# A change to a kernel

A Trainium2 kernel in raw Bass. Each change is traced through the code before it is run; then its result is given, and at the end why.

## The inputs

The reference program's inputs, by name, type and shape:

~~~text
L0_attn_x: float32 [2, 1024, 128]
L0_attn_Wq: float32 [6, 128, 128]
L0_attn_bq: float32 [6, 128]
L0_attn_Wk: float32 [6, 128, 128]
L0_attn_bk: float32 [6, 128]
L0_attn_Wv: float32 [6, 128, 128]
L0_attn_bv: float32 [6, 128]
L0_attn_Wo: float32 [6, 128, 128]
L0_attn_bo: float32 [6, 128]
L0_attn_W1: float32 [6, 128, 512]
L0_attn_b1: float32 [6, 512]
L0_attn_W2: float32 [6, 512, 128]
L0_attn_b2: float32 [6, 128]
L0_attn_ln1_g: float32 [6, 128]
L0_attn_ln1_b: float32 [6, 128]
L0_attn_ln2_g: float32 [6, 128]
L0_attn_ln2_b: float32 [6, 128]
L0_attn_lnf_g: float32 [128]
L0_attn_lnf_b: float32 [128]
L0_ffn_kernel: float32 [128, 128]
L0_ffn_bias: float32 [128]
L0_ffn_a: float32 [128, 16]
L0_ffn_b: float32 [16, 128]
~~~

## The kernel

This version passes the check below. Parts that the changes do not touch are left out, as marked.

~~~python
from contextlib import ExitStack
from itertools import groupby
import concourse.bass as bass
from concourse import mybir
F32 = mybir.dt.float32
F16 = mybir.dt.float16
BF16 = mybir.dt.bfloat16
ALU = mybir.AluOpType
ACT = mybir.ActivationFunctionType
AX_X = mybir.AxisListType.X
P = 128
# ... lines 12 to 18 stand in the diff
TB = T // P
HC = HID // P
KROWS = 101
MSCALE = 256.0
SCALE = float(HD) ** -0.5
# ... lines 24 to 26 left out
def plan_chunks():
# ... lines 28 to 30 left out
    plan, at = [], 0
# ... lines 32 to 35 left out
PLAN = plan_chunks()
CHUNKS = PLAN[-1][0] + 1
# ... lines 38 to 43 left out
def queries(ap, f, bits):
    runs = []
    for free, run in groupby([not (f >> i) & 1 for i in range(bits - 1, -1, -1)] + [True] * 5):
# ... lines 47 to 50 left out
    return v[(slice(None),) + tuple(slice(None) if free else 0 for free, _ in runs)]
def packed(ap, f, bits):
    runs = [len(list(run)) for free, run in
            groupby([not (f >> i) & 1 for i in range(bits - 1, -1, -1)] + [True] * 5) if free]
    names = "abcdefgh"[:len(runs)]
# ... lines 56 to 90 stand in the diff
        def sb(name, shape, dt=F32):
            return ctx.enter_context(nc.sbuf_tensor(name, shape, dt))
# ... lines 93 to 97 left out
        s2 = psum("s2", [P, 2, BANK])
        sums = psum("sums", [P, T])
        work = psum("work", [P, 2, BANK])
        h = sb("h", [P, TILES, D])
        x1 = sb("x1", [P, TILES, D])
        xn = sb("xn", [P, TB, D])
# ... lines 104 to 110 stand in the diff
        kst = sb("kst", [P, 2, T], F16)
        ks = sb("ks", [P, SETS, G, SETS, 32], F16)
        vb = sb("vb", [P, SETS, G, 96], BF16)
        sc = sb("sc", [P, 3, BANK], BF16)
        mrun = sb("mrun", [P, 2, T], BF16)
# ... lines 116 to 124 stand in the diff
        qkv_sb = sb("qkv_sb", [P, 2, 3, D])
        acols_sb = sb("acols_sb", [P, 2, 2])
        wo_sb = sb("wo_sb", [P, D])
        w1_sb = sb("w1_sb", [P, HID])
        w2_sb = sb("w2_sb", [P, HC, D])
        tcols_sb = sb("tcols_sb", [P, 9])
# ... lines 131 to 141 left out
        nm = sb("nm", [P, T])
# ... lines 143 to 176 left out
        q_in, k_in = (q_in0, q_in1, q_in2, q_in3), (k_in0, k_in1, k_in2, k_in3)
        class Work:
            def __init__(self, cur, tail, nxt):
                self.order = work_order(cur is not None, tail is not None, nxt is not None)
            def bank(self, key):
                return work[:, self.order.index(key) % 2, :]
            def claim(self, eng, key):
                i = self.order.index(key)
                if i >= 2:
                    eng.wait_ge(work_free[i % 2], i // 2)
            def filled(self, eng, key):
                eng.wait_ge(work_full, self.order.index(key) + 1)
            def free(self, key):
                return work_free[self.order.index(key) % 2]
# ... lines 191 to 193 left out
        def phases(eng, run):
            def end(n):
                eng.sem_inc(phase_in, 1)
                eng.wait_ge(phase_out, n)
                eng.sem_inc(phase_begun, 1)
# ... lines 199 to 202 left out
            with eng.Fori(0, L - 1) as l:
# ... lines 204 to 206 left out
                end(2 * l + 4)
            run(1, 0, None, None)
            end(2 * L + 1)
            run(None, 1, None, None)
# ... lines 211 to 216 stand in the diff
        for which in ("in", "out"):
            for b in range(B):
                pre_steps += [f"{which}{b}_{s}" for s in ("mv", "rstd", "xn")]
# ... lines 220 to 239 left out
        def value_block(j):
            a, i = divmod(j, 4)
            src = work[32 * a:32 * a + 32, :, :].rearrange("p g (t s i d) -> p (g t) s i d", t=4, s=SETS, i=4)
            def place(part):
                c = 32 * part + HD * i
                return vb[32 * i:32 * i + 32, :, :, c:c + HD].rearrange("p s (t a) d -> p t a s d", a=4)[:, :, a, :, :]
            return src[:, :, :, i, :], place
        block = ctx.enter_context(nc.Block())
        @block.sync
        def _(sp):
            for dst, src in ((fw_sb[:], fw), (fa_sb[:], fa), (fb_sb[0:16, :], fb), (ident_sb[:], ident),
# ... lines 251 to 256 left out
                sp.dma_start(dst, src).then_inc(consts_in, 16)
            sp.dma_start(h[:], x.rearrange("b (t p) d -> p (b t) d", p=P)).then_inc(x_in, 16)
            sp.dma_start(hid[:, 0, :].rearrange("p (t d) -> p t d", t=TB),
                         pos.rearrange("(t p) d -> p t d", p=P)).then_inc(x_in, 16)
            def attn_weights(b, l):
                one = bass.ds(l, 1)
                for i, src in enumerate((wq, wk, wv)):
                    sp.dma_start(qkv_sb[:, b, i, :], src[one, :, :].rearrange("a p n -> (a p) n")).then_inc(attn_w[b], 16)
# ... lines 265 to 279 stand in the diff
                if tail == 0:
                    one = bass.ds(tl, 1)
                    for dst, src in ((tcols_sb[:], tcols), (wo_sb[:], wo), (w1_sb[:], w1)):
                        sp.dma_start(dst, src[one, :, :].rearrange("a p n -> (a p) n")).then_inc(tail_w, 16)
                    sp.dma_start(rows_sb[:].rearrange("p r d -> p (r d)"),
                                 rows[one, :].rearrange("a n -> (a n)").partition_broadcast(P)).then_inc(tail_w, 16)
                    sp.dma_start(w2_sb[:], w2[one, :, :].rearrange("a (c p) n -> p (a c) n", p=P)).then_inc(tail_w, 16)
# ... lines 287 to 292 stand in the diff
                sp.sem_clear(range(S[names[0]].num, S[names[-1]].num + 1))
                sp.sem_inc(phase_out, 1)
# ... lines 295 to 311 left out
            sp.wait_ge(stored, 16 * B)
        @block.tensor
        def _(pe):
            def transposes(b, g, dst):
                for i in range(4):
                    last = pe.transpose(dst[:, i * P:(i + 1) * P], xn[:, 4 * g + i, :], ident_sb[:])
# ... lines 318 to 341 left out
                    prev(pe, f"ln{b}_t{g}")
                    transposes(b, g, work[:, g, :]).then_inc(pre, 1)
# ... lines 344 to 349 stand in the diff
                        pe.wait_ge(ht_ready, 4)
                    for i, kind in enumerate("qk"):
                        for g in range(2):
                            W.claim(pe, (kind, g))
                            pe.matmul(W.bank((kind, g)), qkv_sb[:, nxt, i, :], ht[:, nxt * T + g * BANK:][:, 0:BANK],
                                      start=True, stop=True).then_inc(work_full, 1)
                def values():
                    for g in range(2):
                        W.claim(pe, ("v", g))
                        for i in range(4):
                            mm = pe.matmul(W.bank(("v", g))[:, i * P:(i + 1) * P],
                                           ht[:, nxt * T + (4 * g + i) * P:][:, 0:P], qkv_sb[:, nxt, 2, :],
                                           start=True, stop=True)
                        mm.then_inc(work_full, 1)
                def scores(u, c, dst, nrows, ready):
                    for at, f, q0, n in in_chunk(c):
                        q = qs[0:nrows, u, :]
                        rhs = q[:, q0:q0 + n] if f == 0 else queries(q, f, 5)
                        o = dst[:, at:at + n] if f == 0 else packed(dst[:, at:at + n], f, 5)
                        mm = pe.matmul(o, ks[0:nrows, u, f, :, :].rearrange("p s j -> p (s j)"), rhs,
                                       start=True, stop=True)
# ... lines 371 to 379 stand in the diff
                def second_pass(u, c):
                    n = u * CHUNKS + c
                    if c == 0 and u:
                        pe.wait_ge(ext_done, u)
                    if n >= 2:
                        pe.wait_ge(p_ready, n - 1)
                    scores(u, c, s2[:, c % 2, :], P, s2_ready)
                def weigh(u, c):
                    n = u * CHUNKS + c
                    if c == 0 and u:
                        pe.wait_ge(pv_evac, 2 * u)
# ... lines 391 to 398 stand in the diff
                            if f == 0:
# ... lines 400 to 403 left out
                            for g in range(halves):
                                part = pr[:, g * (cnt // halves):(g + 1) * (cnt // halves)]
# ... lines 406 to 408 left out
                    mm.then_inc(pv_done, 1)
                def turn_max(u):
                    W.claim(pe, ("turn", u))
                    pe.wait_ge(max_step, (first.index(u) + 1) * NMAX)
                    o = W.bank(("turn", u)).bitcast(BF16)
                    for t in range(TB):
                        mm = pe.transpose(o[:, t * P:(t + 1) * P], mrun[:, u % 2, t * P:(t + 1) * P], ident_b[:])
                    mm.then_inc(work_full, 1)
                def extras(u):
                    pe.wait_ge(mx_ready, first.index(u) + 1)
                    W.claim(pe, ("e", u))
                    o = W.bank(("e", u))
                    for t in range(TB):
                        r = slice(96, P) if t < 4 else slice(64, 96)
                        mm = pe.matmul(o[r, (t % 4) * P:(t % 4 + 1) * P], mx[:, t, :], ident_h[:],
                                       start=True, stop=True)
                    mm.then_inc(work_full, 1)
                def max_rows():
                    for g in range(2):
                        W.claim(pe, ("em", g))
                        for i in range(4):
                            t = 4 * g + i
                            mm = pe.matmul(W.bank(("em", g))[:, i * P:(i + 1) * P],
                                           mxe[:, t, :, :, :].rearrange("p s h d -> p (s h d)"), ident_h[:],
                                           start=True, stop=True)
                        mm.then_inc(work_full, 1)
                def masked_sums():
                    pe.wait_ge(y_ready, 1)
                    for g in range(2):
                        W.claim(pe, ("c", g))
                        pe.matmul(W.bank(("c", g)), qkv_sb[:, cur, 2, :], ysub[:, g * BANK:(g + 1) * BANK],
                                  start=True, stop=True).then_inc(work_full, 1)
                def output():
# ... lines 442 to 444 left out
                    for g in range(2):
# ... lines 446 to 450 left out
                        mm.then_inc(work_full, 1)
                def turn(k):
                    pe.wait_ge(xn_ready, k)
# ... lines 454 to 468 stand in the diff
                        W.claim(pe, ("f2", g))
                        for i in range(4):
                            t = 4 * g + i
                            for c in range(HC):
                                mm = pe.matmul(W.bank(("f2", g))[:, i * P:(i + 1) * P],
# ... lines 474 to 522 stand in the diff
                half_ffn("out", b)
        @block.scalar
        def _(act):
# ... lines 526 to 531 stand in the diff
                        for g in range(2):
                            W.filled(act, (kind, g))
                            act.activation(dst[:, 0, g * BANK:(g + 1) * BANK], W.bank((kind, g)), ACT.Identity,
                                           bias=acols_sb[:, nxt, i:i + 1], scale=1.0).then_inc(hi_cast, 1)
                def copy_scores(u, c):
                    n = first.index(u) * CHUNKS + c
                    used = sum(x[-1] for x in in_chunk(c))
# ... lines 539 to 541 left out
                    else:
                        k = first.index(u) * (CHUNKS - 2) + c - 2
                        if k >= 3:
                            act.wait_ge(max_step, max_steps(k - 3))
                        dst = sc[:, k % 3, 0:used]
# ... lines 547 to 557 stand in the diff
                    r = slice(32 * u, 32 * u + 32)
                    act.copy(num[r, cur, :], sums[32:64, :]).then_inc(pv_evac, 1)
                    act.copy(den[r, cur, :], sums[64:96, :]).then_inc(pv_evac, 1)
                def extras(u):
                    W.filled(act, ("e", u))
                    n = first.index(u)
                    act.copy(qs[96:P, u, 0:BANK], W.bank(("e", u))[96:P, :])
                    act.copy(qs[96:P, u, BANK:T], W.bank(("e", u))[64:96, :]).then_inc(ext_done, 1)
                    act.wait_ge(ext_done, n + 1)
                    act.sem_inc(W.free(("e", u)), 1)
                def turned(k):
                    for g in range(2):
                        key = (f"t{k}", g)
                        W.filled(act, key)
                        act.activation(ht[:, tb * T + g * BANK:][:, 0:BANK], W.bank(key), ACT.Identity,
                                       bias=tcols_sb[:, 2 * k + 4:2 * k + 5],
# ... lines 574 to 629 stand in the diff
                        W.freed(act, ("c", g))
# ... lines 631 to 633 left out
        def _(pool):
            steps = [0]
            def done(ins):
                steps[0] += 1
                ins.then_inc(pool_step, 1)
                pool.wait_ge(pool_step, steps[0])
# ... lines 640 to 651 left out
            def run(cur, tb, nxt, nl):
# ... lines 653 to 668 stand in the diff
                        pool.wait_ge(tail_w, 80)
                        done(pool.tensor_tensor(rows_sb[:, 3, :], rows_sb[:, 3, :], rows_sb[:, 1, :], ALU.add))
                    hb = h[:, tb * TB:(tb + 1) * TB, :]
                    done(pool.tensor_tensor(hb, hb, rows_sb[:, 0:1, :].to_broadcast([P, TB, D]), ALU.add))
                    pool.sem_inc(h_ready, 1)
                def norm(k):
                    pool.wait_ge(mv_ready, k + 1)
                    rsqrt(lambda: None, rstd_ready, None)
                def affine(k):
# ... lines 678 to 681 left out
                    pool.sem_inc(h_ready, 1)
                def subset_sums(bit):
                    src = ht[:, cur * T:(cur + 1) * T] if bit == 0 else ysub[:]
# ... lines 685 to 689 left out
                def complements():
                    done(pool.tensor_copy(ylast[:], ysub[:, T - 1:T]))
                    pool.tensor_scalar(ysub[:], ysub[:], -1.0, ylast[:], ALU.mult, ALU.add).then_inc(y_ready, 1)
# ... lines 693 to 726 left out
        def _(dve):
            steps = [0]
            def done(ins):
                steps[0] += 1
                ins.then_inc(dve_step, 1)
                dve.wait_ge(dve_step, steps[0])
# ... lines 733 to 750 left out
            dve.tensor_scalar(qtmp[:, 2:3], work[:, 0, 0:1], 1.0 / 7.0, None, ALU.mult).then_inc(pre, 1)
            after(dve, "scale")
            done(dve.reciprocal(qtmp[:, 3:4], qtmp[:, 2:3]))
            dve.tensor_scalar(weff[:], fw_sb[:], qtmp[:, 3:4], None, ALU.mult).then_inc(pre, 1)
            after(dve, "q_div")
            dve.tensor_scalar(weff[:], weff[:], 12582912.0, None, ALU.add).then_inc(pre, 1)
# ... lines 757 to 760 left out
            dve.tensor_scalar(weff[:], weff[:], qtmp[:, 2:3], None, ALU.mult).then_inc(pre, 1)
# ... lines 762 to 764 left out
            dve.tensor_tensor(weff[:], work[:, 0, 0:D], weff[:], ALU.add).then_inc(pre, 1)
# ... lines 766 to 769 left out
            def turned(name, b):
                for g in range(2):
                    after(dve, f"{name}_t{g}")
                    dve.tensor_copy(ht[:, b * T + g * BANK:][:, 0:BANK], work[:, g, :]).then_inc(pre, 1)
            def half_ffn(which, b):
# ... lines 775 to 778 left out
                for g in range(2):
                    after(dve, f"{which}{b}_f{g}")
                    hg = h[:, b * TB + 4 * g:b * TB + 4 * g + 4, :].rearrange("p t d -> p (t d)")
                    dve.scalar_tensor_tensor(hg, work[:, g, :], 0.5, hg, ALU.mult, ALU.add).then_inc(pre, 1)
                after(dve, f"{which}{b}_fs1")
                dve.tensor_tensor(hb, hb, fbias_sb[:].unsqueeze(1).to_broadcast([P, TB, D]), ALU.add).then_inc(pre, 1)
# ... lines 785 to 804 left out
            dve.sem_inc(pre, 1)
            dve.sem_clear(dve_step)
            def run(cur, tb, nxt, nl):
# ... lines 808 to 813 stand in the diff
                            c = slice(g * BANK, (g + 1) * BANK)
                            dve.wait_ge(hi_cast, 2 * i + g + 1)
                            dve.scalar_tensor_tensor(dst[:, 1, c], W.bank((kind, g)), acols_sb[:, nxt, i:i + 1],
                                                     dst[:, 0, c], ALU.add, ALU.subtract).then_inc(lo_cast, 1)
                            dve.wait_ge(lo_cast, 2 * i + g + 1)
                            dve.sem_inc(W.free((kind, g)), 1)
                def spread_keys(u):
                    dve.wait_ge(k_in[u], 48)
                    for i in range(SETS):
                        ins = dve.tensor_scalar(ks[0:96, u, :, i, :],
                                                kst[0:96, u % 2, :].rearrange("p (g j) -> p g j", g=G),
                                                head_of_row[0:96, i:i + 1], None, ALU.mult)
                    ins.then_inc(stack_ready, 1)
                def running_max(u, c):
                    dve.wait_ge(s1_free, first.index(u) * CHUNKS + c + 1)
                    k = first.index(u) * (CHUNKS - 2) + c - 2
                    n = max_steps(k - 1) if k else 0
                    for at, f, q0, cnt in in_chunk(c):
# ... lines 832 to 834 left out
                        dve.tensor_tensor(m, packed(sc[:, k % 3, at:at + cnt], f, 5), m, ALU.max).then_inc(max_step, 1)
# ... lines 836 to 848 stand in the diff
                    dve.tensor_tensor(num[r, cur, :], sums[0:32, :], num[r, cur, :], ALU.add).then_inc(num_sum, 1)
                def row_max(u):
                    W.filled(dve, ("turn", u))
                    done(dve.tensor_reduce(mt[:], W.bank(("turn", u)).bitcast(BF16).rearrange("p (th j) -> p th j", j=32),
                                           AX_X, ALU.max))
                    dve.sem_inc(W.free(("turn", u)), 1)
                    v = mx[:, :, 5:9]
                    done(dve.scalar_tensor_tensor(v, mt[:].rearrange("p (t h) -> p t h", h=4), -1.0 / MSCALE,
                                                  floor_q.rearrange("p (t h) -> p t h", h=4), ALU.mult, ALU.min))
                    dve.tensor_copy(mxe[:, :, u, :, :], v.unsqueeze(3).to_broadcast([P, TB, 4, HD])).then_inc(mx_ready, 1)
# ... lines 859 to 867 stand in the diff
                        done(dve.reciprocal(den[:, tb, q], den[:, tb, q]))
                    if c == 7:
                        done(dve.tensor_tensor(num[:, tb, :], num[:, tb, :], den[:, tb, :], ALU.mult))
                    if c == 8:
                        if tb == 0:
                            dve.wait_ge(tail_w, 80)
                        dve.tensor_scalar(num[:, tb, :], num[:, tb, :], bv_col, None, ALU.add).then_inc(att_ready, 1)
                def add_stats(k):
                    dve.wait_ge(h_ready, k + 1)
                    for g in range(2):
# ... lines 878 to 880 left out
                        done(dve.tensor_tensor(hg, W.bank(key), hg, ALU.add))
                        dve.sem_inc(W.free(key), 1)
                    tile_stats(tb).then_inc(mv_ready, 1)
# ... lines 884 to 933 stand in the diff
            steps[0] = 0
            for b in range(B):
# ... lines 936 to 940 left out
                dve.tensor_tensor(hb, xn[:], lnf_sb[:, 1:2, :].to_broadcast([P, TB, D]), ALU.add).then_inc(pre, 1)
                after(dve, f"fin{b}_h")
                dve.tensor_tensor(hb, hb, x1[:, b * TB:(b + 1) * TB, :], ALU.add).then_inc(pre, 1)
# ... lines 944 to 997 left out
~~~

## The check

Each version is built for the chip and then run in the instruction-level simulator with its race detector on. The run must end, and the outputs must be finite and agree with the reference within bounds. A version can fail by a data race, a semaphore race, a deadlock, NaN or inf, wrong values, a read of memory that it has not written, or a refusal by the build. The simulator fills memory that was never written with NaN and refuses most reads of bytes that still belong to an earlier tile.

## Change 1, to the kernel above

~~~diff
--- before.py
+++ after.py
@@ -12,7 +12,8 @@
 L, B, T, D, HID, NH = 6, 2, 1024, 128, 512, 16
 HD = D // NH
 SETS = 4
-AHEAD = 2
+AHEAD = 8
+BUFS = 6
 G = 32
 BANK = 512
 TILES = B * T // P
@@ -56,35 +57,82 @@
     return ap.rearrange(f"p ({' '.join(names)}) -> p {' '.join(names)}",
                         **{k: 1 << n for k, n in zip(names, runs)})
 LAG = 2
-AT_RATIO, AT_NORM_1, AT_TURN_1 = (0, 2), (1, 2), (1, 5)
-AT_MLP_2, AT_STATS_2, AT_NORM_2, AT_TURN_2, AT_PROJECT = (2, 3), (2, 6), (2, 9), (2, 12), (3, 1)
+EVAC = 4
+FLOW = [(s, c) for s in (0, 1) for c in range(CHUNKS)]
+MLP_AT = len(FLOW)
+FLOW += [("f1", i) for i in range(2 * HC)]
+FLOW += [(s, c) for s in (2, 3) for c in range(CHUNKS)]
+END_AT = len(FLOW)
+FLOW += [("end", i) for i in range(22)]
+AT_RATIO, AT_OUTPUT, AT_STATS_1 = (0, 2), (0, 12), (0, 14)
+AT_NORM_1, AT_TURN_1 = (1, 2), (1, 5)
+AT_MLP_2, AT_STATS_2, AT_NORM_2, AT_TURN_2 = (2, 3), (2, 6), (2, 9), (2, 12)
+AT_MASKED, AT_PROJECT = (2, 15), (3, 1)
+AT_SPREAD = {2: (0, 5), 3: (1, 5), 0: (3, 6), 1: ("end", 0)}
+START_0 = (3, 8)
+VALUES_AT = 3
 POOL_LO = (4, 9, 14)
-def ahead(u, tail):
-    return AHEAD + 2 * HC if u == 3 and tail else AHEAD
+def at(place):
+    return FLOW.index(place)
+def first_passes(cur, tail, nxt):
+    places = {}
+    if cur:
+        free = [-1] * AHEAD + [i for i in range(END_AT) if tail or FLOW[i][0] != "f1"]
+        for n, x in enumerate((u, c) for u in (1, 2, 3) for c in range(CHUNKS)):
+            places[x] = free[n]
+    if nxt:
+        start = at(START_0) if cur else END_AT
+        for c in range(CHUNKS):
+            places[0, c] = start + c
+    return places
+def products():
+    places = {}
+    for s in range(SETS):
+        for c in range(CHUNKS):
+            i = at((s, c)) + LAG
+            if s:
+                i = max(i, places[s - 1, CHUNKS - 1] + EVAC + c // 2)
+            if places:
+                i = max(i, last)
+            places[s, c] = last = i
+    return places
+def work_uses(cur, tail, nxt):
+    uses = [[] for _ in FLOW]
+    first = first_passes(cur, tail, nxt)
+    if tail:
+        uses[at(AT_OUTPUT)].append("o")
+        uses[at(AT_TURN_1)].append("t1")
+        for i in range(2 * HC):
+            uses[MLP_AT + i].append("f1")
+        uses[at(AT_MLP_2)].append("f2")
+        uses[at(AT_TURN_2)].append("t2")
+    for u in ([1, 2, 3] if cur else []) + ([0] if nxt else []):
+        uses[first[u, CHUNKS - 1] + TURN_LAG].append(("turn", u))
+        uses[first[u, CHUNKS - 1] + EXTRA_LAG].append(("e", u))
+    if cur:
+        uses[at(AT_MASKED)].append("em")
+        uses[at(AT_MASKED)].append("c")
+    if nxt:
+        uses[at(AT_PROJECT)].append("q")
+        uses[at(AT_PROJECT)].append("k")
+        uses[END_AT].append("v")
+    return uses
+TURN_LAG, ROW_LAG, EXTRA_LAG = 2, 4, 6
 def by_pool(s, c):
     return s > 0 and c in POOL_LO
 def lo_count(s, c, pool):
     return sum(by_pool(i, j) == pool for i in range(s + 1) for j in range(CHUNKS) if (i, j) <= (s, c))
 def work_order(cur, tail, nxt):
-    w = []
-    for s in range(SETS):
-        if tail and s == 1:
-            w += [("t1", 0), ("t1", 1)]
-        if tail and s == 2:
-            w += [("f2", 0), ("f2", 1), ("t2", 0), ("t2", 1)]
-        if nxt and s == 3:
-            w += [("q", 0), ("q", 1), ("k", 0), ("k", 1)]
-        if cur and s < SETS - 1:
-            w += [("turn", s + 1), ("e", s + 1)]
-        if cur and s == SETS - 2:
-            w += [("em", 0), ("em", 1), ("c", 0), ("c", 1)]
-        if tail and s == 0:
-            w += [("o", 0), ("o", 1)]
-        if tail and s == 1:
-            w += [("f1", i) for i in range(2 * HC)]
-    if nxt:
-        w += [("v", 0), ("v", 1), ("turn", 0), ("e", 0)]
-    return w
+    order = []
+    for i, place in enumerate(work_uses(cur, tail, nxt)):
+        for use in place:
+            if isinstance(use, tuple):
+                order.append(use)
+            elif use == "f1":
+                order.append((use, i - MLP_AT))
+            else:
+                order += [(use, 0), (use, 1)]
+    return order
 def build(nc, x, wq, wk, wv, wo, w1, w2, acols, tcols, rows, lnf, fw, fbias, fa, fb,
           ident, masks, kextra, qextra, qrows, pos, nmask, out):
     with ExitStack() as ctx:
@@ -104,7 +152,7 @@
         ht = sb("ht", [P, B * T])
         ysub = sb("ysub", [P, T])
         ylast = sb("ylast", [P, 1])
-        csum = sb("csum", [P, B, T])
+        csum = sb("csum", [P, T])
         q_hl = sb("q_hl", [P, 2, T], F16)
         k_hl = sb("k_hl", [P, 2, T], F16)
         qs = sb("qs", [P, SETS, T], F16)
@@ -116,9 +164,9 @@
         mt = sb("mt", [P, 32])
         mx = sb("mx", [P, TB, 32], F16)
         mxe = sb("mxe", [P, TB, SETS, 4, HD], F16)
-        probs = sb("probs", [P, 4, BANK])
-        plo = sb("plo", [P, 4, BANK], BF16)
-        em = sb("em", [P, B, T])
+        probs = sb("probs", [P, BUFS, BANK])
+        plo = sb("plo", [P, BUFS, BANK], BF16)
+        em = sb("em", [P, T])
         num = sb("num", [P, B, T])
         den = sb("den", [P, B, T])
         hid = sb("hid", [P, HC, T])
@@ -211,6 +259,15 @@
             end(2 * L + 2)
         def first_units(cur, nxt):
             return ([1, 2, 3] if cur is not None else []) + ([0] if nxt is not None else [])
+        def stacks(cur, nxt):
+            return ([2, 3] if cur is not None else []) + ([0, 1] if nxt is not None else [])
+        def passes_at(cur, tb, nxt):
+            places = {i: [] for i in range(-1, len(FLOW))}
+            for x, i in first_passes(cur is not None, tb is not None, nxt is not None).items():
+                places[i].append(x)
+            return places
+        weigh_places = products()
+        weigh_at = {i: [x for x, j in weigh_places.items() if j == i] for i in range(len(FLOW))}
         NPRE = {}
         pre_steps = (["amax", "amax_t", "amax_all", "amax_b", "scale", "q_div", "q_round", "q_clip",
                       "w_int4", "fat_t", "fat", "lora", "weff"])
@@ -265,15 +322,13 @@
                 sp.dma_start(acols_sb[:, b, :], acols[one, :, :].rearrange("a p n -> (a p) n")).then_inc(attn_w[b], 16)
             def restack(u, b):
                 r = slice(32 * u, 32 * u + 32)
+                for i, part in enumerate((0, 1, 0)):
+                    sp.dma_start(kst[32 * i:32 * i + 32, u % 2, :], k_hl[r, part, :]).then_inc(k_in[u], 16)
                 for i, part in enumerate((0, 0, 1)):
                     sp.dma_start(qs[32 * i:32 * i + 32, u, :], q_hl[r, part, :]).then_inc(q_in[u], 16)
-                for i, part in enumerate((0, 1, 0)):
-                    sp.dma_start(kst[32 * i:32 * i + 32, u % 2, :], k_hl[r, part, :]).then_inc(k_in[u], 16)
             def run(cur, tail, nxt, nl, tl=None):
                 if cur is not None:
-                    restack(1, cur)
                     restack(2, cur)
-                    sp.wait_ge(stack_ready, 1)
                     restack(3, cur)
                 if nxt is not None:
                     attn_weights(nxt, nl)
@@ -287,6 +342,7 @@
                 if nxt is not None:
                     sp.wait_ge(lo_cast, 4)
                     restack(0, nxt)
+                    restack(1, nxt)
             def clear(n):
                 sp.wait_ge(phase_in, 4 * n)
                 sp.sem_inc(cleared, 1)
@@ -344,6 +400,9 @@
             def run(cur, tb, nxt, nl):
                 W = Work(cur, tb, nxt)
                 first = first_units(cur, nxt)
+                stack = stacks(cur, nxt)
+                passes = passes_at(cur, tb, nxt)
+                uses = work_uses(cur is not None, tb is not None, nxt is not None)
                 def project():
                     pe.wait_ge(attn_w[nxt], 64 * nl + 64)
                     if tb is not None:
@@ -371,9 +430,9 @@
                     mm.then_inc(ready, 1)
                 def first_pass(u, c):
                     n = first.index(u) * CHUNKS + c
-                    if c == 0:
+                    if c == 0 and u != 1:
                         pe.wait_ge(q_in[u], 48)
-                        pe.wait_ge(stack_ready, first.index(u) + 1)
+                        pe.wait_ge(stack_ready, stack.index(u) + 1)
                     if n >= 2:
                         pe.wait_ge(s1_free, n - 1)
                     scores(u, c, s1[:, c % 2, :], KROWS, s1_ready)
@@ -391,8 +450,8 @@
                         pe.wait_ge(num_sum, u)
                     pe.wait_ge(p_ready, n + 1)
                     pe.wait_ge(lo_pool if by_pool(u, c) else lo_dve, lo_count(u, c, by_pool(u, c)))
-                    high = probs[:, n % 4, :].bitcast(BF16).rearrange("p (n two) -> p n two", two=2)[:, :, 1]
-                    for k, weights in enumerate((high, plo[:, n % 4, :])):
+                    high = probs[:, n % BUFS, :].bitcast(BF16).rearrange("p (n two) -> p n two", two=2)[:, :, 1]
+                    for k, weights in enumerate((high, plo[:, n % BUFS, :])):
                         for at, f, q0, cnt in in_chunk(c):
                             pr = weights[:, at:at + cnt]
                             lhs = vb[:, u, f, :]
@@ -454,15 +513,12 @@
                     for g in range(2):
                         W.claim(pe, (f"t{k}", g))
                         transposes(tb, g, W.bank((f"t{k}", g))).then_inc(work_full, 1)
-                def mlp_1():
-                    for i in range(2 * HC):
-                        g, c = divmod(i, HC)
-                        pe.wait_ge(ht_ready, g + 1)
-                        W.claim(pe, ("f1", i))
-                        pe.matmul(W.bank(("f1", i)), w1_sb[:, c * P:(c + 1) * P],
-                                  ht[:, tb * T + g * BANK:][:, 0:BANK], start=True, stop=True).then_inc(work_full, 1)
-                        if cur is not None:
-                            first_pass(3, AHEAD + i)
+                def mlp_1(i):
+                    g, c = divmod(i, HC)
+                    pe.wait_ge(ht_ready, g + 1)
+                    W.claim(pe, ("f1", i))
+                    pe.matmul(W.bank(("f1", i)), w1_sb[:, c * P:(c + 1) * P],
+                              ht[:, tb * T + g * BANK:][:, 0:BANK], start=True, stop=True).then_inc(work_full, 1)
                 def mlp_2():
                     for g in range(2):
                         pe.wait_ge(hid_ready, HC * (g + 1))
@@ -474,49 +530,42 @@
                                                hid[:, c, t * P:(t + 1) * P], w2_sb[:, c, :],
                                                start=(c == 0), stop=(c == HC - 1))
                         mm.then_inc(work_full, 1)
-                if cur is not None:
-                    for c in range(AHEAD):
-                        first_pass(1, c)
-                for s in range(SETS):
-                    for c in range(CHUNKS):
-                        if cur is not None:
-                            second_pass(s, c)
-                            if s + 1 < SETS and c >= ahead(s + 1, tb is not None):
-                                first_pass(s + 1, c)
-                            if c >= LAG:
-                                weigh(s, c - LAG)
-                        if tb is not None:
-                            if (s, c) == AT_TURN_1:
-                                turn(1)
-                            if (s, c) == AT_MLP_2:
-                                mlp_2()
-                            if (s, c) == AT_TURN_2:
-                                turn(2)
-                        if nxt is not None and (s, c) == AT_PROJECT:
+                for u, c in passes[-1]:
+                    first_pass(u, c)
+                for i, place in enumerate(FLOW):
+                    if cur is not None and place[0] in range(SETS):
+                        second_pass(*place)
+                    for u, c in passes[i]:
+                        first_pass(u, c)
+                    if cur is not None:
+                        for u, c in weigh_at[i]:
+                            weigh(u, c)
+                    for use in uses[i]:
+                        if use in [("turn", u) for u in first]:
+                            turn_max(use[1])
+                        if use in [("e", u) for u in first]:
+                            extras(use[1])
+                        if use == "em":
+                            max_rows()
+                        if use == "c":
+                            masked_sums()
+                        if use == "o":
+                            output()
+                        if use == "t1":
+                            turn(1)
+                        if use == "f1":
+                            mlp_1(i - MLP_AT)
+                        if use == "f2":
+                            mlp_2()
+                        if use == "t2":
+                            turn(2)
+                        if use == "q":
                             project()
-                    if cur is not None:
-                        for c in range(CHUNKS - LAG, CHUNKS):
-                            weigh(s, c)
-                        if s + 1 < SETS:
-                            turn_max(s + 1)
-                            if s + 2 < SETS:
-                                for c in range(AHEAD):
-                                    first_pass(s + 2, c)
-                            extras(s + 1)
-                        if s == SETS - 2:
-                            max_rows()
-                            masked_sums()
-                    if tb is not None:
-                        if s == 0:
-                            output()
-                        if s == 1:
-                            mlp_1()
+                        if use == "v":
+                            values()
                 if nxt is not None:
-                    values()
-                    for c in range(CHUNKS):
-                        first_pass(0, c)
-                    turn_max(0)
-                    extras(0)
+                    pe.wait_ge(q_in[1], 48)
+                    pe.wait_ge(stack_ready, len(stack))
             after(pe, "consts")
             phases(pe, run)
             for b in range(B):
@@ -526,6 +575,8 @@
             def run(cur, tb, nxt, nl):
                 W = Work(cur, tb, nxt)
                 first = first_units(cur, nxt)
+                lasts = first_passes(cur is not None, tb is not None, nxt is not None)
+                e_at = {u: lasts[u, CHUNKS - 1] + EXTRA_LAG for u in first}
                 def cast_hi():
                     act.wait_ge(attn_w[nxt], 64 * nl + 64)
                     for i, (kind, dst) in enumerate((("q", q_hl), ("k", k_hl))):
@@ -547,11 +598,11 @@
                     act.copy(dst, s1[:, c % 2, 0:used]).then_inc(s1_free, 1)
                 def exp_scores(u, c):
                     n = u * CHUNKS + c
-                    if n >= 4:
-                        act.wait_ge(pv_done, n - 3)
+                    if n >= BUFS:
+                        act.wait_ge(pv_done, n - BUFS + 1)
                     act.wait_ge(s2_ready, n + 1)
                     used = sum(x[-1] for x in in_chunk(c))
-                    act.activation(probs[:, n % 4, 0:used], s2[:, c % 2, 0:used], ACT.Exp,
+                    act.activation(probs[:, n % BUFS, 0:used], s2[:, c % 2, 0:used], ACT.Exp,
                                    scale=SCALE).then_inc(p_ready, 1)
                 def take_sums(u):
                     act.wait_ge(pv_done, (u + 1) * CHUNKS)
@@ -574,56 +625,57 @@
                                        scale=tcols_sb[:, 2 * k + 3:2 * k + 4]).then_inc(ht_ready, 1)
                         act.wait_ge(ht_ready, 2 * k - 1 + g)
                         act.sem_inc(W.free(key), 1)
-                def gelus():
-                    for i in range(2 * HC):
-                        g, c = divmod(i, HC)
-                        W.filled(act, ("f1", i))
-                        act.activation(hid[:, c, g * BANK:(g + 1) * BANK], W.bank(("f1", i)), ACT.Gelu,
-                                       bias=tcols_sb[:, 1 + c:2 + c], scale=1.0).then_inc(hid_ready, 1)
-                        act.wait_ge(hid_ready, i + 1)
-                        act.sem_inc(W.free(("f1", i)), 1)
+                def gelu(i):
+                    g, c = divmod(i, HC)
+                    W.filled(act, ("f1", i))
+                    act.activation(hid[:, c, g * BANK:(g + 1) * BANK], W.bank(("f1", i)), ACT.Gelu,
+                                   bias=tcols_sb[:, 1 + c:2 + c], scale=1.0).then_inc(hid_ready, 1)
+                    act.wait_ge(hid_ready, i + 1)
+                    act.sem_inc(W.free(("f1", i)), 1)
+                def masked_weights():
+                    for g in range(2):
+                        W.filled(act, ("em", g))
+                        act.activation(em[:, g * BANK:(g + 1) * BANK], W.bank(("em", g)), ACT.Exp,
+                                       scale=SCALE * MSCALE).then_inc(W.free(("em", g)), 1)
+                    for g in range(2):
+                        W.filled(act, ("c", g))
+                        act.copy(csum[:, g * BANK:(g + 1) * BANK], W.bank(("c", g))).then_inc(W.free(("c", g)), 1)
+                def place_values(j):
+                    if j == 0:
+                        W.filled(act, ("v", 1))
                         if cur is not None:
-                            copy_scores(3, AHEAD + i)
-                if cur is not None:
-                    for c in range(AHEAD):
-                        copy_scores(1, c)
-                for s in range(SETS):
-                    for c in range(CHUNKS):
-                        if cur is not None:
-                            exp_scores(s, c)
-                            if s + 1 < SETS and c >= ahead(s + 1, tb is not None):
-                                copy_scores(s + 1, c)
-                        if tb is not None:
-                            if (s, c) == AT_TURN_1:
-                                turned(1)
-                            if (s, c) == AT_TURN_2:
-                                turned(2)
-                        if nxt is not None and (s, c) == AT_PROJECT:
+                            act.wait_ge(pv_done, SETS * CHUNKS)
+                    src, place = value_block(j)
+                    act.copy(place(0), src).then_inc(vb_hi, 1)
+                passes = passes_at(cur, tb, nxt)
+                for u, c in passes[-1]:
+                    copy_scores(u, c)
+                for i, place in enumerate(FLOW):
+                    if cur is not None and place[0] in range(SETS):
+                        exp_scores(*place)
+                    if tb is not None and place[0] == "f1":
+                        gelu(place[1])
+                    for u, c in passes[i]:
+                        copy_scores(u, c)
+                    if cur is not None:
+                        for u in range(SETS):
+                            if i == weigh_places[u, CHUNKS - 1] + 1:
+                                take_sums(u)
+                        if i == at(AT_MASKED) + 1:
+                            masked_weights()
+                    for u in first:
+                        if i == e_at[u] + 1:
+                            extras(u)
+                    if tb is not None:
+                        if place == AT_TURN_1:
+                            turned(1)
+                        if place == AT_TURN_2:
+                            turned(2)
+                    if nxt is not None:
+                        if place == AT_PROJECT:
                             cast_hi()
-                    if cur is not None:
-                        take_sums(s)
-                        if s + 1 < SETS:
-                            if s + 2 < SETS:
-                                for c in range(AHEAD):
-                                    copy_scores(s + 2, c)
-                            extras(s + 1)
-                        if s == SETS - 2:
-                            for g in range(2):
-                                W.filled(act, ("em", g))
-                                act.activation(em[:, cur, g * BANK:(g + 1) * BANK], W.bank(("em", g)), ACT.Exp,
-                                               scale=SCALE * MSCALE).then_inc(W.free(("em", g)), 1)
-                            for g in range(2):
-                                W.filled(act, ("c", g))
-                                act.copy(csum[:, cur, g * BANK:(g + 1) * BANK], W.bank(("c", g))).then_inc(W.free(("c", g)), 1)
-                    if tb is not None and s == 1:
-                        gelus()
-                if nxt is not None:
-                    W.filled(act, ("v", 1))
-                    for c in range(CHUNKS):
-                        copy_scores(0, c)
-                        src, place = value_block(c)
-                        act.copy(place(0), src).then_inc(vb_hi, 1)
-                    extras(0)
+                        if 0 <= i - END_AT - VALUES_AT < CHUNKS:
+                            place_values(i - END_AT - VALUES_AT)
                 if cur is not None:
                     act.wait_ge(pv_evac, 2 * SETS)
                     for g in range(2):
@@ -653,16 +705,16 @@
                 steps[0] = 0
                 def split_weights(u, c):
                     n = u * CHUNKS + c
-                    pool.wait_ge(pv_done, n - 3)
+                    pool.wait_ge(pv_done, n - BUFS + 1)
                     pool.wait_ge(p_ready, n + 1)
                     used = sum(x[-1] for x in in_chunk(c))
-                    w = probs[:, n % 4, 0:used]
+                    w = probs[:, n % BUFS, 0:used]
                     high = w.bitcast(BF16).rearrange("p (n two) -> p n two", two=2)[:, :, 1]
-                    pool.tensor_tensor(plo[:, n % 4, 0:used], w, high, ALU.subtract).then_inc(lo_pool, 1)
+                    pool.tensor_tensor(plo[:, n % BUFS, 0:used], w, high, ALU.subtract).then_inc(lo_pool, 1)
                 def finish_attention():
-                    done(pool.tensor_scalar(em[:, tb, :], em[:, tb, :], 1.0, None, ALU.min))
+                    done(pool.tensor_scalar(em[:], em[:], 1.0, None, ALU.min))
                     pool.sem_inc(em_min, 1)
-                    done(pool.tensor_tensor(hid[:, 0, :], em[:, tb, :], nm[:], ALU.mult))
+                    done(pool.tensor_tensor(hid[:, 0, :], em[:], nm[:], ALU.mult))
                     pool.tensor_tensor(den[:, tb, :], den[:, tb, :], hid[:, 0, :], ALU.add).then_inc(den_ready, 1)
                 def residual_bias():
                     if tb == 0:
@@ -808,6 +860,9 @@
                 W = Work(cur, tb, nxt)
                 first = first_units(cur, nxt)
                 steps[0] = 0
+                passes = passes_at(cur, tb, nxt)
+                lasts = first_passes(cur is not None, tb is not None, nxt is not None)
+                row_at = {u: lasts[u, CHUNKS - 1] + ROW_LAG for u in first}
                 def cast_lo():
                     for i, (kind, dst) in enumerate((("q", q_hl), ("k", k_hl))):
                         for g in range(2):
@@ -836,13 +891,13 @@
                         n += 1
                 def split_weights(u, c):
                     n = u * CHUNKS + c
-                    if n >= 4:
-                        dve.wait_ge(pv_done, n - 3)
+                    if n >= BUFS:
+                        dve.wait_ge(pv_done, n - BUFS + 1)
                     dve.wait_ge(p_ready, n + 1)
                     used = sum(x[-1] for x in in_chunk(c))
-                    w = probs[:, n % 4, 0:used]
+                    w = probs[:, n % BUFS, 0:used]
                     high = w.bitcast(BF16).rearrange("p (n two) -> p n two", two=2)[:, :, 1]
-                    dve.tensor_tensor(plo[:, n % 4, 0:used], w, high, ALU.subtract).then_inc(lo_dve, 1)
+                    dve.tensor_tensor(plo[:, n % BUFS, 0:used], w, high, ALU.subtract).then_inc(lo_dve, 1)
                 def add_sums(u):
                     dve.wait_ge(pv_evac, 2 * u + 1)
                     r = slice(32 * u, 32 * u + 32)
@@ -859,9 +914,9 @@
                 def ratio(c):
                     if c == 0:
                         dve.wait_ge(em_min, 1)
-                        done(dve.tensor_tensor(csum[:, tb, :], csum[:, tb, :], em[:, tb, ::-1], ALU.mult))
+                        done(dve.tensor_tensor(csum[:], csum[:], em[:, ::-1], ALU.mult))
                     if c == 1:
-                        done(dve.tensor_tensor(num[:, tb, :], num[:, tb, :], csum[:, tb, ::-1], ALU.add))
+                        done(dve.tensor_tensor(num[:, tb, :], num[:, tb, :], csum[:, ::-1], ALU.add))
                     if 3 <= c < 7:
                         dve.wait_ge(den_ready, 1)
                         q = slice((c - 3) * T // 4, (c - 2) * T // 4)
@@ -884,50 +939,47 @@
                 def norm(k):
                     dve.wait_ge(rstd_ready, k + 1)
                     normalize(h[:, tb * TB:(tb + 1) * TB, :]).then_inc(xn_ready, 1)
-                if cur is not None:
-                    spread_keys(1)
-                for s in range(SETS):
-                    for c in range(CHUNKS):
-                        if cur is not None:
-                            if s + 1 < SETS and c >= ahead(s + 1, tb is not None):
-                                running_max(s + 1, c)
-                            if not by_pool(s, c):
-                                split_weights(s, c)
-                            if c == CHUNKS // 2 and s + 2 < SETS:
-                                spread_keys(s + 2)
-                        if tb is not None:
-                            if s == 0:
-                                ratio(c - AT_RATIO[1])
-                            if (s, c) == AT_NORM_1:
-                                norm(0)
-                            if (s, c) == AT_STATS_2:
-                                add_stats(1)
-                            if (s, c) == AT_NORM_2:
-                                norm(1)
-                        if nxt is not None and (s, c) == AT_PROJECT:
+                def low_values(j):
+                    src, place = value_block(j)
+                    dve.wait_ge(vb_hi, 4 * (j // 4) + 4)
+                    dve.tensor_tensor(place(1), src, place(0), ALU.subtract).then_inc(vb_lo, 1)
+                    if j == CHUNKS - 1:
+                        dve.wait_ge(vb_lo, CHUNKS)
+                        for g in range(2):
+                            dve.sem_inc(W.free(("v", g)), 1)
+                for i, place in enumerate(FLOW):
+                    if cur is not None and place[0] in range(SETS) and not by_pool(*place):
+                        split_weights(*place)
+                    for u, c in (passes[-1] if i == 0 else []) + passes[i]:
+                        if c >= 2:
+                            running_max(u, c)
+                    for u in first:
+                        if i == row_at[u]:
+                            row_max(u)
+                    if cur is not None:
+                        for u in range(SETS):
+                            if i == weigh_places[u, CHUNKS - 1] + 2:
+                                add_sums(u)
+                    for u in stacks(cur, nxt):
+                        if place == AT_SPREAD[u]:
+                            spread_keys(u)
+                    if tb is not None:
+                        if i < CHUNKS:
+                            ratio(i - at(AT_RATIO))
+                        if place == AT_STATS_1:
+                            add_stats(0)
+                        if place == AT_NORM_1:
+                            norm(0)
+                        if place == AT_STATS_2:
+                            add_stats(1)
+                        if place == AT_NORM_2:
+                            norm(1)
+                    if nxt is not None:
+                        if place == AT_PROJECT:
                             dve.wait_ge(attn_w[nxt], 64 * nl + 64)
                             cast_lo()
-                    if cur is not None:
-                        if s + 1 < SETS:
-                            row_max(s + 1)
-                        add_sums(s)
-                    if tb is not None and s == 0:
-                        add_stats(0)
-                    if tb is not None and cur is not None and s == 1:
-                        for c in range(AHEAD, ahead(3, True)):
-                            running_max(3, c)
-                if nxt is not None:
-                    spread_keys(0)
-                    for c in range(CHUNKS):
-                        if c >= AHEAD:
-                            running_max(0, c)
-                        src, place = value_block(c)
-                        dve.wait_ge(vb_hi, 4 * (c // 4) + 4)
-                        dve.tensor_tensor(place(1), src, place(0), ALU.subtract).then_inc(vb_lo, 1)
-                    dve.wait_ge(vb_lo, CHUNKS)
-                    for g in range(2):
-                        dve.sem_inc(W.free(("v", g)), 1)
-                    row_max(0)
+                        if 0 <= i - END_AT - VALUES_AT < CHUNKS:
+                            low_values(i - END_AT - VALUES_AT)
                 if cur is not None:
                     dve.wait_ge(num_sum, SETS)
             phases(dve, run)
~~~

### Trace

1. Hunks in order.
- Constants: `AHEAD` 2→8, and `BUFS = 6` is new.
- The nested `s`/`c` loops become one list `FLOW`, with `first_passes`, `products`, `work_uses` and a derived `work_order`.
- `csum` and `em` lose the `B` dimension; `probs` and `plo` go from 4 slots to `BUFS`.
- Helpers `stacks`, `passes_at`, `weigh_places` and `weigh_at` are new.
- Sync: `restack` loads keys first, unit 1 is stacked one phase early, and `sp.wait_ge(stack_ready, 1)` is gone.
- Tensor, scalar and vector: each `run` walks `FLOW`. `n % 4` becomes `n % BUFS`, and the `pv_done` thresholds follow.
- Pool: the same slot change, and unindexed `em`.

2. Sizes. `AT_MASKED` is `(2, 15)` and is looked up in `FLOW`, so `CHUNKS` is at least 16. `value_block(j)` takes `32 * a` with `a = j // 4`, so 16 blocks fill 128 partitions. `CHUNKS` is therefore 16. With `HC` = 4, `FLOW` holds sets 0 and 1 at 0–31, `f1` at 32–39, set 2 at 40–55, set 3 at 56–71 and `end` at 72–93. `END_AT` is 72 and the length is 94.

3. Space. `probs` grows by 2 × 512 × 4 = 4096 bytes per partition and `plo` by 2 × 512 × 2 = 2048. `csum` and `em` each shrink by 1024 × 4 = 4096. The net is 2048 bytes less, so space closes.

4. Slot reuse with six buffers. The write of chunk n goes to slot n % 6, last used by chunk n−6. `act.wait_ge(pv_done, n - BUFS + 1)` at n = 6 waits for 1, the finished product of chunk 0; at n = 63 it waits for 58, chunk 57. Both `split_weights` use the same threshold. The earliest pool chunk is (1, 4), n = 20, so its unguarded wait asks for 15. The rotation is sound.

5. Single-batch `em` and `csum`. Could the new batch overwrite values the tail still reads? ACT writes them at 56, after `W.filled(act, ("em", g))`. PE fills `em` only after earlier `work` claims, which include `o`, `t1` and `t2`. The tail's later residual steps follow `att_ready`, and `ratio` raises that after its reads of `csum` and after `den_ready`, which follows the pool's reads of `em`. The inside of `output()` is left out, but `turn(1)` depends on `xn_ready`, which follows `add_stats(0)`, later on DVE than `ratio`. That chain orders the reuse.

6. `first_passes` for a phase with `cur`: `free` begins with eight entries of −1. Hence (1, 0)…(1, 7) are at −1, (1, 8) at 0 and (1, 15) at 7. Unit 0 of the next batch runs from `at(START_0)` = 64 to 79.

7. Start of the first phase with `cur`, on ACT. Before place 0 it runs `for u, c in passes[-1]: copy_scores(u, c)`, eight copies. Only after them comes `exp_scores(0, 0)`. For unit 1, `first.index(1)` is 0, so `k = c - 2`. The `if` branch above the `else` is left out; the `k` formula and DVE's `c >= 2` put c = 0 and 1 in it. Then c = 2, 3, 4 give k = 0, 1, 2 with no `max_step` wait. c = 5 gives k = 3, and `if k >= 3: act.wait_ge(max_step, max_steps(k - 3))` waits for the running maximum of k = 0, chunk (1, 2), because `sc` has three slots.

8. Who raises `max_step`? DVE, in `running_max`. At i = 0 its loop starts with `if cur is not None and place[0] in range(SETS) and not by_pool(*place): split_weights(*place)`. `by_pool(0, 0)` is false because s = 0. `split_weights(0, 0)` executes `dve.wait_ge(p_ready, n + 1)`, that is `p_ready >= 1`. The loop over `(passes[-1] if i == 0 else []) + passes[i]` stands after it, so the −1 passes run on DVE only after that wait.

9. Could `p_ready` reach 1 another way? Its increment is in `exp_scores`, on ACT, behind the copy of (1, 5). ACT waits for DVE's `max_step`, DVE waits for ACT's `p_ready`. The Trainium skill gives ScalarE and VectorE strict FIFO queues, so neither later instruction can overtake. PE gives no way out: (1, 7) has n = 7 and waits `s1_free >= 6`, while ACT has made five copies, c = 0 to 4. `second_pass(0, 0)` is queued behind that, so `s2_ready` also stays 0.

10. Does the old order show that this is new? With `AHEAD = 2` the copies issued ahead were c = 0 and 1, neither with a running maximum, and DVE called `running_max` before `split_weights`. The new order with eight ahead makes the cycle, on every schedule.

11. The other end of the same phase. DVE's `row_max(0)` is at 79 + 4 = 83 and waits for `("turn", 0)`. PE's claim of that bank needs `("v", 0)` freed, and DVE frees it in `low_values(15)`, at 72 + 3 + 15 = 90. That is a second cycle, later on the path.

12. The opening phase, `cur` None. The call is in left-out lines, but `start = at(START_0) if cur else END_AT` shows the case is meant. Unit 0 runs at 72–87, `turn` at 89, `row_max` at 91, PE `extras` at 93. ACT tests `i == e_at[u] + 1`, 94, and the last index is 93. ACT's `extras(0)` is never emitted, so `qs[96:P, 0, :]` misses its maximum rows. The last PE `work_full` increment then has no waiter before the phase's `sem_clear`, a possible clear race. A semaphore operation on a sequencer does not show that an earlier matmul completed, the Trainium skill states. The cleared range's `names` are left out, so this stays possible, not proven. Bad `qs` values would first be read by `second_pass(0, 0)`, which step 9 shows is never reached.

13. Stacks. `stacks` gives [2, 3, 0, 1] with both batches, and spreads sit at 5, 21, 62 and 72, in the order of the `stack_ready` counts. The first passes of units 2, 3 and 0 start at 8, 24 and 64, so those waits are met in order. Unit 1 is covered by the phase-end waits `pe.wait_ge(q_in[1], 48)` and `pe.wait_ge(stack_ready, len(stack))`.

14. Weighing. The cycle of steps 7–9 is certain at the start of the first phase with attention and comes before any use of the missing rows. The dropped `extras(0)` could be flagged earlier as a semaphore race, but that depends on unseen lines. The forecast is a deadlock between ACT at the copy of (1, 5) and DVE at `split_weights(0, 0)`.

Verdict before the run: it deadlocks (chance of passing: 2 in 100).

### Result

The version failed with a semaphore race.

~~~text
SemaphoreRace: SP (I-87) clears semaphore 111:work_full from 8 to 0 but is not ordered after these increments of it, which may then land after it:
  PE (I-423) (incremented it to 8)
~~~

## Trying a fix

Step 12 found it: PE (I-423) is `extras(0)`, raising `work_full` to 8 for `("e", 0)`; ACT's index 94 never comes, so SP (I-87) clears unordered. `FLOW` must reach that consumer, and the order cycles behind it, including steps 7 to 11's, need breaking.

~~~diff
--- before.py
+++ after.py
@@ -64,5 +64,5 @@
 FLOW += [(s, c) for s in (2, 3) for c in range(CHUNKS)]
 END_AT = len(FLOW)
-FLOW += [("end", i) for i in range(22)]
+FLOW += [("end", i) for i in range(24)]
 AT_RATIO, AT_OUTPUT, AT_STATS_1 = (0, 2), (0, 12), (0, 14)
 AT_NORM_1, AT_TURN_1 = (1, 2), (1, 5)
@@ -112,5 +112,5 @@
     if cur:
         uses[at(AT_MASKED)].append("em")
-        uses[at(AT_MASKED)].append("c")
+        uses[at(AT_MASKED) + 1].append("c")
     if nxt:
         uses[at(AT_PROJECT)].append("q")
@@ -118,5 +118,5 @@
         uses[END_AT].append("v")
     return uses
-TURN_LAG, ROW_LAG, EXTRA_LAG = 2, 4, 6
+TURN_LAG, ROW_LAG, EXTRA_LAG = 2, 4, 7
 def by_pool(s, c):
     return s > 0 and c in POOL_LO
@@ -675,6 +675,7 @@
                         if place == AT_PROJECT:
                             cast_hi()
-                        if 0 <= i - END_AT - VALUES_AT < CHUNKS:
-                            place_values(i - END_AT - VALUES_AT)
+                        for j in range(CHUNKS):
+                            if END_AT + VALUES_AT + j // 2 == i:
+                                place_values(j)
                 if cur is not None:
                     act.wait_ge(pv_evac, 2 * SETS)
@@ -948,8 +949,11 @@
                         for g in range(2):
                             dve.sem_inc(W.free(("v", g)), 1)
+                for u, c in passes[-1]:
+                    if c >= 2:
+                        running_max(u, c)
                 for i, place in enumerate(FLOW):
                     if cur is not None and place[0] in range(SETS) and not by_pool(*place):
                         split_weights(*place)
-                    for u, c in (passes[-1] if i == 0 else []) + passes[i]:
+                    for u, c in passes[i]:
                         if c >= 2:
                             running_max(u, c)
@@ -979,6 +983,7 @@
                             dve.wait_ge(attn_w[nxt], 64 * nl + 64)
                             cast_lo()
-                        if 0 <= i - END_AT - VALUES_AT < CHUNKS:
-                            low_values(i - END_AT - VALUES_AT)
+                        for j in range(CHUNKS):
+                            if END_AT + VALUES_AT + j // 2 == i:
+                                low_values(j)
                 if cur is not None:
                     dve.wait_ge(num_sum, SETS)
~~~

PE's last `extras(0)` moves to 94 and ACT's to 95, inside 96 places. Early maxima precede `split_weights(0, 0)`; values are freed at 82, before `row_max(0)` at 83. `EXTRA_LAG` 7 puts e1 and e3 level with the frees at 14 and 46, and `c` moves to 56, where ACT frees `em`. Unit 3 without a tail is tight: ACT's extras at 55, needed at 56. The left-out Pool order is the main risk; a pass is more likely than not. Chance of passing: 66 in 100.

The patched version passed the check.

The run confirms that the clear is now ordered and that the patched order completes; the version was not run on a chip. It cures the fault: ACT's `extras(0)` is back with its work. `range(23)` alone would have given place 94, so the other hunks serve cycles read from the code and no run tested them alone. `AHEAD` and `START_0` stay; given up are one place of lag for extras and for `c`, and one value block per place.

## Why change 1 failed

The deciding rule is the Trainium skill's, in its PSUM page: a semaphore increment on the sequencer shows only that earlier matmuls were dispatched. So PE's `eng.sem_inc(phase_in, 1)` does not order the eighth `work_full` increment before the clear. Before the change, ACT called `extras(0)` outside any place list.

A chip would be harmed (not run): a late increment could start the next phase at 1. If the cycle of steps 7–9 were broken, `second_pass` would read rows `qs[96:P, 0, :]` without their new values.

The trace in hindsight. Step 12 reached the cause but closed it as "possible, not proven", and step 14 put a later deadlock first. The cleared range did not need its names: each `run` makes a new `Work`, and `filled` counts from zero, so `work_full` has to be cleared between phases. The opening phase's uses are q and k four, v two, turn and extras one each: eight, with no waiter for the eighth.

The cycles of steps 7–9 and 11 follow from the printed code, but the failing run ended before them. The trace missed others. With a tail, PE's `extras(1)` at 13 claims the bank of `("o", 0)`, freed by `add_stats(0)` at 14, behind a `split_weights(0, 14)` that needs PE's place 14. `extras(3)` at 45 has the same shape against `add_stats(1)` at 46.

Step 5 has ACT write `em` at 56 but does not ask who waits: `masked_sums` at 55 claims the bank of `("em", 0)`, freed only after `exp_scores(3, 0)`, which needs PE's place 56. In the patched version these three frees fall at the places of their claims, where PE has already issued its `second_pass`. With attention on both sides, `("v", 0)` is freed at 82, one place after PE's claim at 81, and this is safe because nothing before that free needs PE past 81.

To carry over. When engines walk one shared place list with different lags, check for every phase, the opening one first, that each consumer's place lies inside the list. A compute instruction whose only waiter falls off the end, with no drain or other covering wait behind it, leaves its increment unordered with the phase's clear. Then follow the waits before each bank's free: none of them may need a step that the claiming engine issues after its claim.
